# A change to a kernel

A Trainium2 kernel in raw Bass. Each change is traced through the code before it is run; then its result is given, and at the end why.

## The inputs

From the reference program:

~~~python
kernel_name = 'mk_gnn_preln_d4_gnn_r8_3448a7'
~~~

The reference program's inputs, by name, type and shape:

~~~text
x: float32 [12500, 16]
src: int32 [412500]
dst: int32 [412500]
edge_attr_16: float32 [412500, 16]
edge_attr_6: float32 [412500, 6]
edge_attr_8: float32 [412500, 8]
edge_type_90: int32 [412500]
edge_weight: float32 [412500]
node_vec1: float32 [12500, 1]
L0_gnn_weight: float32 [16]
L0_gnn_self_loop_weight: float32 []
L1_gnn_W_msg_tp: float32 [16, 8, 16]
L1_gnn_W_msg_lin: float32 [16, 16]
L1_gnn_W_upd_tp: float32 [16, 16, 16]
L1_gnn_W_upd_lin: float32 [16, 16]
L2_gnn_Ws: float32 [16, 16]
L2_gnn_Wa: float32 [1, 48]
L2_gnn_weight: float32 [30, 16, 16]
L2_gnn_w_comp: float32 [90, 30]
L3_gnn_kW1: float32 [6, 128]
L3_gnn_kb1: float32 [128]
L3_gnn_kW2: float32 [128, 128]
L3_gnn_kb2: float32 [128]
L3_gnn_kW3: float32 [128, 256]
L3_gnn_kb3: float32 [256]
L3_gnn_root_W: float32 [4, 16, 16]
L3_gnn_root_b: float32 [4, 16]
~~~

## The kernel

This version passes the check below. Parts that the changes do not touch are left out, as marked.

~~~python
from contextlib import ExitStack, contextmanager
import numpy as np
import concourse.bass as bass
from concourse import mybir
F32 = mybir.dt.float32
I32 = mybir.dt.int32
BF16 = mybir.dt.bfloat16
F16 = mybir.dt.float16
F8 = mybir.dt.float8e4
ALU = mybir.AluOpType
ACT = mybir.ActivationFunctionType
AX = mybir.AxisListType.X
P = 128
N = 12500
E = 412500
D = 16
NQ = -(-N // P)
NP_ = P * NQ
C = 12
G = 4
# ... lines 21 to 26 stand in the diff
DD = D * D
CHUNKS = T // C
CE = C * P
CW = C + 1
TURN_GROUPS = HALVES * GROUPS
GE = G * P
RELS = 90
BASES = 30
KDIM = 128
EDIM = 6
EDGE8 = 8
DEPTH = 4
LN_EPS = 1e-5
OWNERS = P // D
RANGE = NP_ // OWNERS
BANK = 4
RCOLS = RANGE // BANK
KT = -(-RANGE // P)
PIECES = 3
LAST = RANGE - (KT - 1) * P
NEAR = KT // 2
SHARES = tuple(tuple(range(g * KT // GROUPS, (g + 1) * KT // GROUPS)) for g in range(GROUPS))
PLACE_SHIFT = 2.0 ** -12
HOT_SLOPE = 2.0 ** 22
HOT_IS = 2.0 ** -5
ADDED = 8
HOT = C - ADDED
BLOCKS = -(-NQ // 8)
FILL = 14
ROUND = 1.5 * 2.0 ** 23
class Chain:
    def __init__(self, eng, sem, base=0):
        self.eng, self.sem, self.base, self.n = eng, sem, base, 0
    def step(self, ins):
        ins.then_inc(self.sem, 1)
        self.n += 1
        self.eng.wait_ge(self.sem, self.base + self.n)
def unique(nc, name):
    return f"{name}_{nc.next_id()}"
@contextmanager
def phase(nc, *names):
    sems = [nc.alloc_semaphore(unique(nc, n)) for n in names]
    with nc.Block() as block:
        yield (block, *sems)
    nc.clear_and_free_semaphores(sems)
    nc.all_engine_barrier()
def blockwise(b):
    places = min(8, NQ - 8 * b)
    return b * 128, places, places * D
def bcast(ap, axis, n):
    v = ap.unsqueeze(axis)
    return v.broadcast_to([n if k == axis else s for k, s in enumerate(v.shape)])
def build(nc, a, out):
    with ExitStack() as ctx:
        def sb(name, shape, dt=F32, where=ctx):
            return where.enter_context(nc.sbuf_tensor(unique(nc, name), shape, dt))
        def ps(name, shape, where, dt=F32):
            return where.enter_context(nc.psum_tensor(unique(nc, name), shape, dt))
        def dram(name, shape, dt=F32):
            return nc.dram_tensor(name, shape, dt).ap()
        table16 = dram("table16", (NP_, D))
        table32 = dram("table32", (NP_, 2 * D))
        sums16 = dram("sums16", (EP + P, D))
        sums32 = dram("sums32", (EP + P, 2 * D))
        scattered = dram("scattered", (NP_, D))
        added = [dram(f"added{y}", (NP_ + P, D)) for y in range(ADDED)]
        place_row = dram("place_row", (EP + 2 * CE,))
        range_row = dram("range_row", (EP + 2 * CE,), F16)
        starts = dram("starts", (EP + NP_, D))
        rel_flat = dram("rel_flat", (D * RELS * D,))
        type_row = dram("type_row", (EP,), F16)
        kept = [dram(f"kept{b}", (TURNS * GROUPS, P, G * DD)) for b in range(HALVES)]
        x = sb("x", [P, NQ * D])
        h = sb("h", [P, NQ * D])
        agg = sb("agg", [P, NQ * 2 * D])
        tmp = sb("tmp", [P, NQ * D])
# ... lines 103 to 172 left out
def constants(nc, a, SB):
# ... lines 174 to 193 left out
    with ExitStack() as ctx:
        ii = ctx.enter_context(nc.sbuf_tensor(unique(nc, "iota_i32"), [P, RANGE], I32))
        with phase(nc, "zeroed", "loaded", "iota_made", "dve_step") as (block, zeroed, loaded, iota_made, dve_step):
            @block.gpsimd
            def _(pool):
                pool.iota(ii[:, :], pattern=[[1, RANGE]], base=0, channel_multiplier=0).then_inc(iota_made, 1)
                pool.wait_ge(dve_step, 3)
                pool.iota(ii[:, 0:1], pattern=[[0, 1]], base=0, channel_multiplier=1).then_inc(iota_made, 1)
            @block.sync
            def _(sp):
                for dst, src in loads:
                    sp.dma_start(dst, src).then_inc(loaded, 16)
# ... lines 206 to 210 left out
            def _(dve):
# ... lines 212 to 219 left out
                c = Chain(dve, dve_step)
# ... lines 221 to 232 left out
def destinations(nc, a, SB):
# ... lines 234 to 243 left out
    with ExitStack() as ctx:
# ... lines 245 to 254 left out
        with phase(nc, "loaded", "blocks_in", "diag_made", "row_made", "falls_made", "total_made", "dve_step") as (
                block, loaded, blocks_in, diag_made, row_made, falls_made, total_made, dve_step):
            @block.scalar
            def _(act):
                for dst, src in blocks:
                    act.dma_start(dst, src).then_inc(blocks_in, 16)
                act.wait_ge(blocks_in, 16 * len(blocks))
            @block.sync
            def _(sp):
                sp.dma_start(ti[:, :], a["dst"]).then_inc(loaded, 16)
# ... lines 265 to 271 left out
            def _(dve):
                c = Chain(dve, dve_step)
# ... lines 274 to 306 left out
def source_places(nc, a, SB):
    with ExitStack() as ctx:
# ... lines 309 to 311 left out
        with phase(nc, "loaded", "dve_step") as (block, loaded, dve_step):
# ... lines 313 to 316 left out
            def _(dve):
                c = Chain(dve, dve_step)
# ... lines 319 to 321 left out
def rows_and_weights(nc, a, SB):
    with ExitStack() as ctx:
# ... lines 324 to 336 left out
        with phase(nc, "rows_in", "types_in", "types_made", "rows_made", "rows_stored", "basis_in", "rep_made", "rel_summed",
                   "rel_copied", "rel_stored", "rel_back_in", "dve_step") as (
                block, rows_in, types_in, types_made, rows_made, rows_stored, basis_in, rep_made, rel_summed,
                rel_copied, rel_stored, rel_back_in, dve_step):
# ... lines 341 to 367 left out
                for k in range(3):
                    pe.matmul(p_vec[:, k * D:(k + 1) * D], war[:, k, :], ws[:, :], start=True, stop=True)
                mm = pe.matmul(p_col[:, :], wsr[:, :, :].rearrange("d o f -> d (o f)"), wa[:, 0:1], start=True, stop=True)
                mm.then_inc(rel_summed, 1)
            @block.vector
            def _(dve):
                c = Chain(dve, dve_step)
                dve.wait_ge(basis_in, 64)
                dve.tensor_copy(war[:, :, :], bcast(wa[:, :], 2, P)).then_inc(rep_made, 1)
                dve.tensor_copy(wsr[:, :, :], bcast(ws[:, :], 1, OWNERS)).then_inc(rep_made, 1)
                dve.wait_ge(rows_in, 16)
                c.step(dve.tensor_copy(key[:, :], ti[:, :]))
                dve.wait_ge(rel_summed, 1)
                dve.tensor_copy(made[:, :, :].rearrange("r i o -> r (i o)"), p_rel[:, :]).then_inc(rel_copied, 1)
                dve.tensor_copy(SB["wvec"][:, :], p_vec[:, :])
                dve.tensor_copy(SB["fold_rel"][:, D:D + 1], p_col[:, :])
                split_index(dve, c, key[:, :], RANGE, own[:, :], key[:, :], tf[:, :])
                c.step(dve.tensor_scalar(key[:, :], key[:, :], PLACE_SHIFT, None, ALU.add))
                dve.tensor_copy(range16[:, :], own[:, :]).then_inc(rows_made, 1)
                dve.wait_ge(types_in, 16)
                dve.tensor_copy(types16[:, :], types_i[:, :]).then_inc(types_made, 1)
                dve.wait_ge(rel_back_in, 16)
                for k in range(PIECES):
                    part = SB["wrel"][:, k, :].rearrange("r (o i) -> r i o", i=D)
                    c.step(dve.tensor_copy(part, back[:, :, :]))
                    if k < PIECES - 1:
                        c.step(dve.tensor_tensor(back[:, :, :], back[:, :, :], part, ALU.subtract))
def norm_by_vector(dve, c, SB, var_made, root_made):
    x3, h3, tmp3, stat = SB["x3"], SB["h3"], SB["tmp3"], SB["stat"]
    mean, var, root, inv = (stat[:, k, :] for k in range(4))
    c.step(dve.tensor_reduce(mean, x3, AX, ALU.add))
    c.step(dve.tensor_scalar(mean, mean, 1.0 / D, None, ALU.mult))
    c.step(dve.tensor_tensor(tmp3, x3, bcast(mean, 2, D), ALU.subtract))
    c.step(dve.tensor_tensor(h3, tmp3, tmp3, ALU.mult))
    c.step(dve.tensor_reduce(var, h3, AX, ALU.add))
    dve.tensor_scalar(var, var, 1.0 / D, LN_EPS, ALU.mult, ALU.add).then_inc(var_made, 1)
    dve.wait_ge(root_made, 1)
    c.step(dve.reciprocal(inv, root))
    c.step(dve.tensor_tensor(tmp3, tmp3, bcast(inv, 2, D), ALU.mult))
    c.step(dve.tensor_scalar(h3, tmp3, 0.0, None, ALU.max))
def norm_by_scalar(act, SB, var_made, root_made):
    act.wait_ge(var_made, 1)
    act.activation(SB["stat"][:, 2, :], SB["stat"][:, 1, :], ACT.Sqrt).then_inc(root_made, 1)
def layernorm(nc, SB):
    with phase(nc, "var_made", "root_made", "dve_step") as (block, var_made, root_made, dve_step):
        @block.vector
        def _(dve):
            norm_by_vector(dve, Chain(dve, dve_step), SB, var_made, root_made)
        @block.scalar
        def _(act):
            norm_by_scalar(act, SB, var_made, root_made)
def store_table(nc, rows, table):
    with phase(nc, "stored") as (block, stored):
        @block.sync
        def _(sp):
            sp.dma_start(table.rearrange("(p q) f -> p (q f)", p=P), rows[:, :]).then_inc(stored, 16)
            sp.wait_ge(stored, 16)
@contextmanager
def when(eng, SB, only_unsorted):
    if only_unsorted:
        unsorted = eng.value_load(SB["unsorted"][0:1, 0:1], min_val=0, max_val=1)
        with eng.If(unsorted > 0):
            yield
    else:
        yield
def turns(eng, body):
    body(0, True)
    with eng.Fori(1, TURNS) as i:
        body(i, False)
def rounds(eng, body):
    for k in range(RING):
        body(k, k, 0, k)
    whole = (CHUNKS - RING + 1) // RING
    with eng.Fori(1, whole) as q:
        for r in range(RING):
# ... lines 443 to 453 stand in the diff
    X = {"weighted": 4, "relational": C // 4, "kernel_net": 0, "kernel_kept": 4}[kind]
    FW = D + 1 if kind == "relational" else D
    fold = SB["fold_rel"] if kind == "relational" else SB["fold"]
    XH = -(-X // 4)
    XC = X * P // max(XH, 1)
    J0 = C - X
    AHEAD = 1 if kind == "relational" else 2
    XE = X * P
    EARLY = RING - 1
    copies = kind != "kernel_net"
    sums = SB["sums32"] if F == 32 else SB["sums16"]
    sums_v = sums[0:EP, :].rearrange("(p t) f -> p (t f)", p=P)
    contw = SB["contw"]
    tail = SB["tail"]
    with ExitStack() as ctx:
        def sb(name, shape, dt=F32):
            return ctx.enter_context(nc.sbuf_tensor(unique(nc, name), shape, dt))
        def ps(name, shape):
            return ctx.enter_context(nc.psum_tensor(unique(nc, name), shape, F32))
        src_at = sb("src_at", [P, T], I32)
        idx = sb("idx", [P, RING, C], I32)
        got = sb("got", [P, RING, C * W])
        msg = sb("msg", [P, HALVES, F, CW])
        mask = sb("mask", [P, HALVES, F, CW])
        run = sb("run", [P, HALVES, F, CW])
        outb = sb("outb", [P, HALVES, C, F])
        if X:
            tparts = sb("tparts", [P, PIECES, KT, P], BF16)
            place_b = sb("place_b", [P, HALVES, XE])
            range_b = sb("range_b", [P, HALVES, XE], F16)
            place_hot = sb("place_hot", [P, HALVES, KT, XE], F8)
            picked = sb("picked", [P, XE])
            in_place = [ps(f"in_place{k}", [P, XH * 512])[:, :].rearrange("p (h e) -> p h e", h=XH)[:, :, 0:XC] for k in range(HALVES)]
            in_row = [ps(f"in_row{k}", [P, 512])[:, 0:X * FW] for k in range(HALVES)]
            whole = SB["rows"][:, 0:KT * P].rearrange("p (t c) -> p t c", t=KT)
            table_v = table.rearrange("(o r) f -> r o f", o=OWNERS)[:, :, 0:D]
        if kind == "weighted":
            weights = sb("weights", [P, T])
            hist = ps("hist", [P, 512])[:, 0:NQ]
            ohp = sb("ohp", [P, HALVES, C, P], BF16)
            ohq = sb("ohq", [P, HALVES, C, NQ], BF16)
        if kind in ("relational", "kernel_net"):
            prod = sb("prod", [P, 2, G * DD])
        if kind == "kernel_kept":
            prod = sb("prod", [P, C * DD])
            rows_p = [ps(f"rows_p{k}", [P, 512])[:, 0:J0 * W] for k in range(HALVES)]
            w_in = sb("w_in", [P, HALVES, GROUPS, G * DD])
        elif kind != "weighted":
            wmat = [ps(f"wmat{k}", [P, G * DD]) for k in range(2)]
        if kind == "relational":
            types = sb("types", [RELS, HALVES, CE], F16)
            onehot = sb("onehot", [RELS, HALVES, CE], BF16)
            attr = sb("attr", [P, HALVES, C * D])
            eprod = sb("eprod", [P, C * D])
            esum = sb("esum", [P, C])
            emix = sb("emix", [P, C])
        if kind == "kernel_net":
            attr = sb("attr", [EDIM, HALVES, CE])
            h1p = [ps(f"h1p{k}", [P, GE]) for k in range(2)]
            h2p = [ps(f"h2p{k}", [P, GE]) for k in range(2)]
            h1 = sb("h1", [KDIM, 2, GE])
            h2 = sb("h2", [KDIM, 2, GE])
            wcopy = sb("wcopy", [P, GROUPS, G * DD])
        names = ["weights_in", "first_in", "src_in", "idx_made", "got_in0", "got_in1", "got_in2", "got_in3",
                 "got_used0", "got_used1", "got_used2", "got_used3", "attr_in0", "attr_in1",
                 "attr_used0", "attr_used1", "w_made", "w_used", "h1_made", "h1_ready", "h2_made", "h2_ready",
                 "hot_made", "hot_used", "out_made", "stored0", "stored1", "dve_step", "run_cleared", "turn_open", "fetch_open",
                 "place_in0", "place_in1", "range_in0", "range_in1", "places_hot", "in_place_made", "picked_made", "in_row_made", "fetched",
                 "added_clear", "kept0", "kept1", "kept2", "kept3", "mask_made", "scanned", "cleared", "w_copied", "rows_made", "whole_clear", "near_in", "far_in", "whole_step", "near_parts", "far_parts",
                 "w_in0", "w_in1", "w_in2", "w_in3", "w_in4", "w_in5", "w_in6", "w_in7"]
        with phase(nc, *names) as (block, *sems):
            S = dict(zip(names, sems))
            got_in, got_used = ([S[f"{n}{r}"] for r in range(RING)] for n in ("got_in", "got_used"))
            attr_in, attr_used, stored, place_in, range_in = (
                [S[f"{n}0"], S[f"{n}1"]] for n in ("attr_in", "attr_used", "stored", "place_in", "range_in"))
            kept_out = [S[f"kept{n}"] for n in range(GROUPS)]
            w_landed = [S[f"w_in{n}"] for n in range(HALVES * GROUPS)]
            w_made, w_used, dve_step, out_made = S["w_made"], S["w_used"], S["dve_step"], S["out_made"]
            @block.sync
            def _(sp):
                def load_whole():
                    for t in range(0, NEAR, 2):
                        sp.dma_start(whole[:, t, :].rearrange("r (o f) -> r o f", o=OWNERS), table_v[t * P:(t + 1) * P, :, :]).then_inc(S["near_in"], 16)
                    for t in range(NEAR, KT - 1, 2):
                        sp.dma_start(whole[:, t, :].rearrange("r (o f) -> r o f", o=OWNERS), table_v[t * P:(t + 1) * P, :, :]).then_inc(S["far_in"], 16)
                    sp.wait_ge(S["whole_clear"], 1)
                    for s in range(PIECES):
                        sp.dma_start(whole[s * LAST:(s + 1) * LAST, KT - 1, :].rearrange("r (o f) -> r o f", o=OWNERS),
                                     table_v[(KT - 1) * P:RANGE, :, :]).then_inc(S["far_in"], 16)
                def load(k, r, q, at):
                    i, b = q * (RING // HALVES) + r // HALVES, r % HALVES
                    first = at is not None and at < HALVES
                    if not first:
                        if kind in ("relational", "kernel_net"):
                            sp.wait_ge(attr_used[b], i)
                    if kind == "relational":
                        sp.dma_start(attr[:, b, :], a["edge_attr_16"][:, bass.ts(k, C * D)]).then_inc(attr_in[b], 16)
                        sp.dma_start(types[:, b, :], SB["type_row"][bass.ts(k, CE)].partition_broadcast(RELS)).then_inc(attr_in[b], 16)
                    if kind == "kernel_net":
                        sp.dma_start(attr[:, b, :], a["edge_attr_6"][:, bass.ts(k, CE)]).then_inc(attr_in[b], 16)
                    if kind == "kernel_kept":
                        for g in range(GROUPS):
                            if not first:
                                sp.wait_ge(w_used, k * 2 - (1 if g < GROUPS - 1 else 0))
                            sp.dma_start(w_in[:, b, g, :], SB["kept"][b][bass.ds(i * GROUPS + g, 1), :, :].rearrange("k p w -> (k p) w")).then_inc(w_landed[b * GROUPS + g], 16)
                    if X and (at is None or at + AHEAD < CHUNKS):
                        sp.wait_ge(S["places_hot"], k + AHEAD)
                        sp.wait_ge(S["picked_made"], k + AHEAD)
                        if at is None or at + AHEAD + 1 < CHUNKS:
                            load_places(k + AHEAD + 1, (b + AHEAD + 1) % HALVES)
                        load_ranges(k + AHEAD, (b + AHEAD) % HALVES)
                    if kind == "kernel_net" and (at is None or at >= 1):
                        keep(k - 1, 1 - b, i + b - 1)
                    if not first:
                        store(k - HALVES, b)
                    if kind == "weighted" and at is not None and at >= CHUNKS - ADDED // 2:
                        clear_added(2 * (CHUNKS - 1 - at), 2 * (CHUNKS - at))
                def clear_added(y0, y1):
                    for y in range(y0, y1):
                        sp.dma_start(SB["added"][y][0:NP_, :].rearrange("(p n t) f -> p n (t f)", p=P, t=FILL),
                                     bcast(SB["zero_b"][:, 0:2 * FILL * D].bitcast(F32), 1, NQ // FILL)).then_inc(S["added_clear"], 16)
                        sp.dma_start(SB["added"][y][NP_:NP_ + P, :], SB["zero_b"][:, 0:2 * D].bitcast(F32)).then_inc(S["added_clear"], 16)
                def keep(k, b, i):
                    for g in range(GROUPS):
                        sp.wait_ge(S["w_copied"], k * GROUPS + g + 3)
                        sp.dma_start(SB["kept"][b][bass.ds(i * GROUPS + g, 1), :, :].rearrange("k p w -> (k p) w"),
                                     wcopy[:, g, :]).then_inc(kept_out[g], 16)
                def load_places(k, b):
                    sp.dma_start(place_b[:, b, :], SB["place_row"][bass.ds(k * CE + J0 * P, XE)].partition_broadcast(P)).then_inc(place_in[b], 16)
                def load_ranges(k, b):
                    sp.dma_start(range_b[:, b, :], SB["range_row"][bass.ds(k * CE + J0 * P, XE)].partition_broadcast(P)).then_inc(range_in[b], 16)
                def store(k, b):
                    sp.wait_ge(out_made, k + 1)
                    sp.dma_start(sums_v[:, bass.ts(k, C * F)], outb[:, b, :, :].rearrange("p j f -> p (j f)")).then_inc(stored[b], 16)
                sp.dma_start(src_at[:, 0:EARLY * C], a["src"][:, 0:EARLY * C]).then_inc(S["first_in"], 16)
                sp.dma_start(src_at[:, EARLY * C:T], a["src"][:, EARLY * C:T]).then_inc(S["src_in"], 16)
                if kind == "weighted":
                    sp.dma_start(weights[:, :], a["edge_weight"]).then_inc(S["weights_in"], 16)
                if X:
                    load_places(0, 0)
                    load_places(1, 1)
                    for k in range(AHEAD):
                        load_ranges(k, k)
                    load_whole()
                    if AHEAD == 2:
                        sp.wait_ge(S["places_hot"], 1)
                        load_places(2, 0)
                rounds(sp, load)
                if kind == "kernel_net":
                    keep(CHUNKS - 1, 1, TURNS - 1)
                    for g in range(GROUPS):
                        sp.wait_ge(kept_out[g], CHUNKS * 16)
                for b in range(HALVES):
                    store(CHUNKS - HALVES + b, b)
                for b in range(HALVES):
                    sp.wait_ge(stored[b], 16 * TURNS)
                if kind == "weighted":
                    sp.wait_ge(S["added_clear"], 16 * 2 * ADDED)
            @block.gpsimd
            def _(pool):
                def chunk(k, r, q, at):
                    if at is None or at >= RING:
                        if kind == "kernel_kept":
                            pool.wait_ge(S["rows_made"], k - RING + 1)
# ... lines 618 to 625 stand in the diff
                def in_place_sums(b, shares, opening=False):
                    for q in shares:
                        for t in SHARES[q]:
                            if opening and t == NEAR:
                                pe.wait_ge(S["far_parts"], 1)
                            for s in range(PIECES if t < KT - 1 else 1):
                                for h in range(XH):
                                    mm = pe.matmul(in_place[b][:, h, :], tparts[:, s, t, :], place_hot[:, b, t, h * XC:(h + 1) * XC],
                                                   start=(t == 0 and s == 0), stop=(t == KT - 1))
                        if q == GROUPS - 1:
                            mm.then_inc(S["in_place_made"], 1)
                def in_row_sums(k, b, at=None):
                    if kind == "kernel_kept":
                        if at != 0:
                            pe.wait_ge(w_used, k * 2)
                    else:
                        pe.wait_ge(S["fetched"], k + 1)
                    pe.wait_ge(S["picked_made"], k + 2)
                    for j in range(X):
                        mm = pe.matmul(in_row[b][:, j * FW:(j + 1) * FW], picked[:, j * P:(j + 1) * P], fold[:, :], start=True, stop=True)
                    mm.then_inc(S["in_row_made"], 1)
                def fetch_ahead(k, b, at):
                    if at is None or at + 2 < CHUNKS:
                        pe.wait_ge(S["places_hot"], k + 3)
                        pe.wait_ge(S["picked_made"], k + 2)
                        pe.sem_inc(S["fetch_open"], 1)
                        in_place_sums(b, range(GROUPS))
                    if at is None or at + 1 < CHUNKS:
                        in_row_sums(k + 1, 1 - b)
                def whole_turns(body):
                    with pe.Fori(0, TURNS - 1) as i:
                        for b in range(HALVES):
                            body(i * HALVES + b, b, None)
                    for b in range(HALVES):
                        body(CHUNKS - HALVES + b, b, CHUNKS - HALVES + b)
                if X:
                    pe.wait_ge(S["near_parts"], 1)
                    for b in range(AHEAD):
                        pe.wait_ge(S["places_hot"], b + 1)
                        in_place_sums(b, range(GROUPS), opening=b == 0)
                    if AHEAD == 2:
                        in_row_sums(0, 0, 0)
                if kind == "weighted":
                    pe.matmul(hist[:, :], SB["zero_b"][:, 0:P], SB["zero_b"][:, 0:NQ], start=True, stop=False, skip_group_check=True)
                    def weighted_chunk(k, b, at):
                        fetch_ahead(k, b, at)
                        pe.wait_ge(S["hot_made"], k + 1)
                        for j in range(C):
                            mm = pe.matmul(hist[:, :], ohp[:, b, j, :], ohq[:, b, j, :], start=False, stop=False, skip_group_check=True)
                        mm.then_inc(S["hot_used"], 1)
                    whole_turns(weighted_chunk)
                    return
                def matrices(s, s2, weights, moving_parts):
                    pe.wait_ge(S["w_copied"] if kind == "kernel_net" else w_used, s + 1)
                    for j in range(G):
                        for m, moving in enumerate(moving_parts):
                            mm = pe.matmul(wmat[s2][:, j * DD:(j + 1) * DD], weights[:, j * P:(j + 1) * P], moving,
                                           start=(m == 0), stop=(m == len(moving_parts) - 1))
                    mm.then_inc(w_made, 1)
                if kind == "relational":
                    def relational_chunk(k, b, at):
                        pe.wait_ge(S["hot_made"], k + 1)
                        more = at is None or at + 1 < CHUNKS
                        for g in range(GROUPS):
                            if g == 0 and more:
                                pe.wait_ge(S["places_hot"], k + 2)
                            matrices(k * GROUPS + g, (b * GROUPS + g) % 2, onehot[:, b, g * GE:(g + 1) * GE],
                                     [SB["wrel"][:, m, :] for m in range(PIECES)])
                            if g == 1:
                                in_row_sums(k, b)
                            if more:
                                in_place_sums(1 - b, (g,))
                    whole_turns(relational_chunk)
                    return
                if kind == "kernel_kept":
# ... lines 701 to 728 left out
            def _(act):
# ... lines 730 to 750 left out
                def spread_mask(k, b, first):
                    if not first:
                        act.wait_ge(S["scanned"], k - 1)
                    act.activation(mask[:, b, :, :], bcast(contw[:, bass.ts(k, CW)], 1, F), ACT.Copy).then_inc(S["mask_made"], 1)
                def turn_out(k, b, i, first):
# ... lines 756 to 758 left out
                    act.activation(outb[:, b, :, :].rearrange("p j f -> p f j"), run[:, b, :, 1:CW], ACT.Copy).then_inc(out_made, 1)
                def rows_over(k, b, r, q, first):
                    act.wait_ge(got_in[r], (q + 1) * (16 * J0))
                    if not first:
                        act.wait_ge(w_used, k * 2 - 1)
                    act.activation(rows_p[b], got[:, r, 0:J0 * W], ACT.Copy).then_inc(S["rows_made"], 1)
# ... lines 765 to 774 left out
                def chunk(k, r, q, at):
                    i, b = q * (RING // HALVES) + r // HALVES, r % HALVES
# ... lines 777 to 788 left out
                    if kind == "kernel_kept" and (at is None or at + 1 < CHUNKS):
                        rows_over(k + 1, 1 - b, (r + 1) % RING, q + (r + 1) // RING, at == 0)
# ... lines 791 to 813 left out
            def _(dve):
# ... lines 815 to 817 left out
                dve.memset(run[:, 1, :, :], 0.0).then_inc(S["run_cleared"], 1)
                dve.wait_ge(S["run_cleared"], 1)
                if kind != "weighted":
                    dve.sem_inc(w_used, 2)
                if kind == "kernel_net":
                    for n in ("h1_ready", "h2_ready", "h2_made", "w_made", "w_copied"):
                        dve.sem_inc(S[n], 2)
                def hot_relations(k, i, b, at):
# ... lines 826 to 828 left out
                    dve.tensor_scalar(onehot[:, b, :], types[:, b, :], SB["iota_col"][0:RELS, 0:1], None, ALU.is_equal).then_inc(S["hot_made"], 1)
                def hot_places(i, b, first):
                    k = i * HALVES + b
                    if not first:
                        dve.wait_ge(S["hot_used"], i * HALVES + (b - 1))
                    for j in range(C):
                        t = bass.ds(k * C + j, 1)
                        dve.tensor_scalar(ohp[:, b, j, :], SB["iota_b"][:, :], SB["srange"][:, t], None, ALU.is_equal)
                        ins = dve.tensor_scalar(ohq[:, b, j, :], SB["iota_b"][:, 0:NQ], SB["splace"][:, t], None, ALU.is_equal)
                    ins.then_inc(S["hot_made"], 1)
                def next_idx(k, r, q, at):
                    if at is None or at >= RING:
                        dve.wait_ge(got_in[r], q * (16 * J0))
                    dve.tensor_copy(idx[:, r, :], src_at[:, bass.ts(k, C)]).then_inc(S["idx_made"], 1)
# ... lines 843 to 850 left out
                def fetch(k, b, r):
                    rows_x = got[:, r, J0 * W:C * W].rearrange("p (j f) -> p j f", f=W)
# ... lines 853 to 858 left out
                def scan(k, b, first):
                    dve.wait_ge(S["mask_made"], k + 1)
                    if not first:
                        dve.wait_ge(out_made, k - 1)
# ... lines 863 to 865 left out
                def idx_ahead(k, r, q, at):
                    if at is None or at + EARLY < CHUNKS:
                        next_idx(k + EARLY, (r + EARLY) % RING, q + (r + EARLY) // RING, None if at is None else at + EARLY)
                def message_columns(b, j0, tiles):
                    return msg[:, b, 0:D, 1 + j0:1 + j0 + tiles].rearrange("p o j -> p j o")
                def weighted_chunk(k, r, q, at):
                    i, b = q * (RING // HALVES) + r // HALVES, r % HALVES
                    first = at is not None and at < HALVES
                    c = Chain(dve, dve_step, base=k * 2)
                    rows_v = got[:, r, :].rearrange("p (j f) -> p j f", f=W)
# ... lines 876 to 882 left out
                    dve.wait_ge(got_in[r], (q + 1) * (16 * J0))
                    c.step(dve.tensor_tensor(msg[:, b, :, 1:CW], rows_v.rearrange("p j f -> p f j"), bcast(weights[:, bass.ts(k, C)], 1, F), ALU.mult))
                    dve.sem_inc(got_used[r], 1)
                    scan(k, b, first)
                    assert c.n == 2, c.n
                def kept_chunk(k, r, q, at):
                    i, b = q * (RING // HALVES) + r // HALVES, r % HALVES
                    first = at is not None and at < HALVES
                    c = Chain(dve, dve_step, base=k * 3)
                    near, far = J0, X
# ... lines 893 to 897 left out
                    dve.tensor_tensor(prod_v[:, 0:near, :, :], w_v[:, 0:near, :, :],
                                      bcast(rows_p[b].rearrange("p (j f) -> p j f", f=W), 2, D), ALU.mult).then_inc(w_used, 1)
# ... lines 900 to 913 left out
                def matrix_chunk(k, r, q, at):
                    i, b = q * (RING // HALVES) + r // HALVES, r % HALVES
                    first = at is not None and at < HALVES
                    c = Chain(dve, dve_step, base=k * per_chunk)
                    rows_v = got[:, r, :].rearrange("p (j f) -> p j f", f=W)
                    s0 = i * TURN_GROUPS + b * GROUPS
                    idx_ahead(k, r, q, at)
                    if kind == "kernel_net":
                        c.step(dve.tensor_copy(mask[:, b, :, :], bcast(contw[:, bass.ts(k, CW)], 1, F)))
# ... lines 923 to 927 left out
                    dve.wait_ge(got_in[r], (q + 1) * (16 * J0))
                    def product(g):
                        s2 = (b * GROUPS + g) % 2
                        if kind == "kernel_net":
# ... lines 932 to 934 left out
                            elif b:
# ... lines 936 to 965 left out
                    dve.sem_inc(got_used[r], 1)
                    dve.sem_inc(attr_used[b], 1)
# ... lines 968 to 971 left out
                    else:
# ... lines 973 to 975 left out
                        dve.sem_inc(S["scanned"], 1)
                        if not first:
                            dve.wait_ge(stored[b], i * 16)
                        dve.tensor_copy(outb[:, b, :, :].rearrange("p j f -> p f j"), run[:, b, :, 1:CW]).then_inc(out_made, 1)
# ... lines 980 to 1007 left out
                if X:
                    split_table()
                    dve.sem_inc(S["fetched"], 2)
                    dve.sem_inc(S["picked_made"], 1)
# ... lines 1012 to 1020 left out
                if kind == "weighted":
                    dve.wait_ge(S["hot_used"], TURNS * HALVES)
                    dve.tensor_copy(SB["inv_deg"][:, :], hist[:, :])
def node_slots(nc, SB):
    deg, node_at, stat = SB["inv_deg"], SB["node_at"], SB["stat"]
    incl, has, t2 = stat[:, 0, :], stat[:, 1, :], stat[:, 2, :]
    with ExitStack() as ctx:
# ... lines 1028 to 1030 left out
        with phase(nc, "scanned", "offset", "dve_step") as (block, scanned, offset, dve_step):
# ... lines 1032 to 1036 left out
            def _(dve):
                c = Chain(dve, dve_step)
# ... lines 1039 to 1054 left out
def first_rows(nc, a, SB, table):
    with ExitStack() as ctx:
        head_at = ctx.enter_context(nc.sbuf_tensor(unique(nc, "head_at"), [P, C], I32))
        with phase(nc, "at_in", "head_in", "placed") as (block, at_in, head_in, placed):
            @block.sync
            def _(sp):
                sp.dma_start(head_at[:, :], a["dst"][:, 0:C]).then_inc(at_in, 16)
            @block.gpsimd
            def _(pool):
                for q in range(NQ):
                    pool.indirect_dma_start(
                        out=SB["starts"], out_offset=bass.IndirectOffsetOnAxis(ap=SB["first_at"][:, q:q + 1], axis=0),
                        in_=SB["h"][:, q * D:(q + 1) * D], in_offset=None).then_inc(placed, 16)
                pool.wait_ge(at_in, 16)
                pool.indirect_dma_start(
                    out=SB["head"][:, :], out_offset=None, in_=table,
                    in_offset=bass.IndirectOffsetOnAxis(ap=head_at[:, 0:1], axis=0)).then_inc(head_in, 16)
                pool.wait_ge(placed, 16 * NQ)
                pool.wait_ge(head_in, 16)
def rows_unsorted(nc, a, SB, table):
    starts_v = SB["starts"][0:EP, :].rearrange("(p t) f -> p (t f)", p=P)
    parts_v = table.rearrange("(o r) f -> r o f", o=OWNERS)
    dst_flat = a["dst_row"].rearrange("p t -> (p t)")
    FOURS = T // G
    with ExitStack() as ctx:
# ... lines 1080 to 1093 left out
        with phase(nc, "zeroed", "table_in", "key_in", "hot_made", "placed", "picked_made", "rows_made", "found_made", "stored", "dve_step") as (
                block, zeroed, table_in, key_in, hot_made, placed, picked_made, rows_made, found_made, stored, dve_step):
# ... lines 1096 to 1100 left out
            def _(sp):
                def turn(k, first):
                    if not first:
                        sp.wait_ge(hot_made, k)
                    sp.dma_start(key_i[:, :], dst_flat[bass.ts(k, GE)].partition_broadcast(P)).then_inc(key_in, 16)
                    sp.wait_ge(found_made, k + 1)
                    sp.dma_start(starts_v[:, bass.ts(k, G * D)], found[:, :]).then_inc(stored, 16)
# ... lines 1108 to 1115 left out
            def _(pe):
                def turn(k, first):
                    pe.wait_ge(hot_made, k + 1)
# ... lines 1119 to 1130 left out
            def _(dve):
                def turn(k, first):
                    c = Chain(dve, dve_step, base=k * 4 + 2 * PIECES - 1)
# ... lines 1134 to 1138 left out
                    ins.then_inc(hot_made, 1)
# ... lines 1140 to 1147 left out
                with when(dve, SB, True):
                    dve.memset(whole[:, KT - 1, :], 0.0).then_inc(zeroed, 1)
                    dve.wait_ge(table_in, 16 * KT)
                    c = Chain(dve, dve_step)
# ... lines 1152 to 1157 left out
def edge_pass_scatter(nc, a, SB):
    SPLITS = 3
    with ExitStack() as ctx:
# ... lines 1161 to 1179 left out
        before = agg_b[:, HALVES * ADDED * P:(HALVES + 1) * ADDED * P].rearrange("p (y q) -> p y q", y=ADDED)
# ... lines 1181 to 1195 left out
        names = ["attr_in0", "attr_in1", "st_in0", "st_in1", "src_in0", "src_in1", "turned", "mask_made", "filled", "repeated", "xrep_made", "outer_made",
                 "msg_made", "silu_made", "cut", "spread_made", "hot_made", "scattered", "same_made", "same_summed", "rows_made",
                 "dve_step", "turn_open", "lower_made", "taken_out", "turned_p", "turned_s", "out_stored", "out_back",
                 "table_in0", "table_in1", "table_in2", "table_in3", "table_taken"] + [f"added{y}" for y in range(ADDED)]
        with ExitStack() as pctx:
# ... lines 1201 to 1206 left out
            with phase(nc, *names) as (block, *sems):
# ... lines 1208 to 1221 left out
                def _(sp):
                    def load(k, b, i, at):
                        if at is None or at >= HALVES:
                            sp.wait_ge(S["turned"], k - 1)
                        sp.dma_start(st[:, b, :], starts_v[:, bass.ts(k, C * D)]).then_inc(st_in[b], 16)
                        if at is None or at >= HALVES:
                            sp.wait_ge(S["outer_made"], (k - 1) * GROUPS)
                        sp.dma_start(attr[:, b, :], bcast(a["edge_attr_8"][:, bass.ts(k, CE)], 0, D)).then_inc(attr_in[b], 16)
                        if at is None or at >= HALVES:
                            sp.wait_ge(S["same_made"], k - 1)
                        sp.dma_start(src_b[:, b, :], src_flat[bass.ds(k * CE + HOT * P, ADDED * P)].partition_broadcast(P)).then_inc(src_in[b], 16)
# ... lines 1233 to 1252 left out
                def _(pool):
                    def add(k, b, i, at):
                        pool.wait_ge(S["rows_made"], k + 1)
                        half = ADDED // 2
                        for tables in (range(0, half), range(half, ADDED)):
# ... lines 1258 to 1260 left out
                            pool.sem_inc(S["turn_open"], 1)
                            for y in tables:
                                pool.indirect_dma_start(
                                    out=SB["added"][y], out_offset=bass.IndirectOffsetOnAxis(ap=add_idx[:, b, y:y + 1], axis=0),
                                    in_=add_rows[:, b, y * D:(y + 1) * D], in_offset=None, compute_op=ALU.add).then_inc(added[y], 16)
# ... lines 1266 to 1269 left out
                def _(pe):
# ... lines 1271 to 1289 left out
                    def scatter(k, b, j):
                        if j == 0:
                            pe.wait_ge(S["spread_made"], k + 1)
                        pe.wait_ge(S["hot_made"], k * HOT + j + 1)
# ... lines 1294 to 1335 left out
                def _(act):
                    def take_starts(k, b, i, at):
# ... lines 1338 to 1341 left out
                        act.activation(mask[:, b, :, :], bcast(contw[:, bass.ts(k, CW)], 1, D), ACT.Copy).then_inc(S["mask_made"], 1)
# ... lines 1343 to 1363 left out
                def _(dve):
                    dve.tensor_scalar(lower[:, :], SB["iota_row"][:, :], SB["iota_col"][:, 0:1], None, ALU.is_lt).then_inc(S["lower_made"], 1)
                    dve.wait_ge(S["lower_made"], 1)
                    def fill(k, b, c, at):
# ... lines 1368 to 1377 left out
                        dve.sem_inc(S["filled"], 1)
# ... lines 1379 to 1385 left out
                    def cut(k, b, c, at):
# ... lines 1387 to 1395 left out
                        dve.sem_inc(S["cut"], 1)
                    def spread_out(k, b, c, at):
                        if at is None or at >= HALVES:
                            dve.wait_ge(S["scattered"], k - 1)
                        c.step(dve.tensor_tensor(owner[:, :, :], bcast(SB["srange"][:, bass.ds(k * C, HOT)], 1, OWNERS),
# ... lines 1401 to 1407 left out
                        dve.sem_inc(S["spread_made"], 1)
                    def places(k, b, tiles):
                        for j in tiles:
                            dve.tensor_scalar(hot[:, b, j, :], SB["iota_place"][:, :], SB["splace"][:, bass.ds(k * C + j, 1)],
                                              None, ALU.is_equal).then_inc(S["hot_made"], 1)
                    def first_of_same(k, b, i, c, at):
                        last_tiles = bass.ds(k * C + HOT, ADDED)
# ... lines 1415 to 1418 left out
                        dve.sem_inc(S["same_made"], 1)
# ... lines 1420 to 1432 left out
                    def turn(k, b, i, at):
                        c = Chain(dve, S["dve_step"], base=4 + (k - 1) * (PREPARE + 2) if at is None or at >= 1 else 4)
# ... lines 1435 to 1457 left out
                    c = Chain(dve, S["dve_step"])
# ... lines 1459 to 1462 left out
                    c = Chain(dve, S["dve_step"], base=4 + (k - 1) * (PREPARE + 2) + PREPARE)
# ... lines 1464 to 1482 left out
def settle(nc, a, SB, sums, F, kind, table, depth=None):
# ... lines 1484 to 1493 left out
    with ExitStack() as ctx:
# ... lines 1495 to 1515 left out
        with phase(nc, "carried", "fix_spread", "fix_summed", "fix_copied", "all_in", "root_turned_p", "root_turned_s", "root_mapped", "root_taken",
                   "fixed", "scaled", "added_up", "made", "table_stored", "var_made", "root_made", "norm_step", "loaded", "spread_made", "hot_made", "hot_used", "dve_step", "summed", "turned_p", "turned_s", "stored", "back") as (
                block, carried, fix_spread, fix_summed, fix_copied, all_in, root_turned_p, root_turned_s, root_mapped, root_taken,
                fixed, scaled, added_up, made, table_stored, var_made, root_made, norm_step, loaded, spread_made, hot_made, hot_used, dve_step, summed, turned_p, turned_s, stored, back):
            @block.gpsimd
            def _(pool):
                for q in range(NQ):
                    pool.indirect_dma_start(
                        out=agg[:, q * F:(q + 1) * F], out_offset=None, in_=sums,
                        in_offset=bass.IndirectOffsetOnAxis(ap=SB["node_at"][:, q:q + 1], axis=0)).then_inc(all_in, 16)
# ... lines 1526 to 1542 left out
            def _(sp):
                def part_sums(part):
                    def load(k, first):
                        if part or not first:
                            sp.wait_ge(hot_used, (part * CHUNKS + k) * C)
                        src = sums[0:EP, :].rearrange("(p t) f -> p t f", p=P)
                        sp.dma_start(msg[:, :, :], src[:, bass.ts(k, C), part * D:(part + 1) * D]).then_inc(loaded, 16)
                        sp.dma_start(keys_i[:, :], a["dst"][:, bass.ts(k, C)]).then_inc(loaded, 16)
# ... lines 1551 to 1563 left out
                if table is None:
                    return
                if kind == "kernel":
                    for n in range(2):
                        cols = slice(n * HALF * D, (n + 1) * HALF * D)
                        sp.wait_ge(made, n + 1)
                        sp.dma_start(table.rearrange("(p q) f -> p (q f)", p=P)[:, cols], h[:, cols]).then_inc(table_stored, 16)
                    sp.wait_ge(table_stored, 32)
                else:
                    sp.wait_ge(made, 1)
                    sp.dma_start(table.rearrange("(p q) f -> p (q f)", p=P), h[:, :]).then_inc(table_stored, 16)
                    sp.wait_ge(table_stored, 16)
            @block.tensor
            def _(pe):
                def part_sums(part):
                    def scatter(k, first):
                        pe.wait_ge(spread_made, part * CHUNKS + k + 1)
                        for j in range(C):
                            pe.wait_ge(hot_made, (part * CHUNKS + k) * C + j + 1)
# ... lines 1583 to 1586 left out
                            mm.then_inc(hot_used, 1)
# ... lines 1588 to 1617 left out
            def _(dve):
                def part_sums(part):
                    def prepare(k, first):
                        n = part * CHUNKS + k
                        c = Chain(dve, dve_step, base=n * 11)
# ... lines 1623 to 1639 left out
                        dve.sem_inc(spread_made, 1)
                        for j in range(C):
                            if part or not (first and j < HOTS):
                                dve.wait_ge(hot_used, n * C + (j - HOTS + 1))
                            dve.tensor_scalar(hot[:, j % HOTS, :], SB["iota_place"][:, :], place[:, j:j + 1],
                                              None, ALU.is_equal).then_inc(hot_made, 1)
                        assert c.n == 11, c.n
                    chunks(dve, prepare)
                    dve.wait_ge(hot_used, (part + 1) * CHUNKS * C)
# ... lines 1649 to 1702 left out
                dve.sem_inc(made, 1)
def node_update_1(nc, SB):
# ... lines 1705 to 1708 left out
    with ExitStack() as ctx:
# ... lines 1710 to 1718 left out
        with phase(nc, "turned", "turn_taken", "mapped", "map_taken", "w_made", "w_used", "reduced", "silu_made",
                   "back", "back_taken", "out_made", "out_taken", "added_up") as (
                block, turned, turn_taken, mapped, map_taken, w_made, w_used, reduced, silu_made,
                back, back_taken, out_made, out_taken, added_up):
# ... lines 1723 to 1725 left out
            def _(pe):
# ... lines 1727 to 1749 left out
                def map_out(n):
                    c0, places, w = blockwise(n)
                    pe.wait_ge(back_taken, n + 1)
                    pe.matmul(p2[:, P:P + w], usT[0:w, n % 2, :], SB["bd_out"][0:w, 0:w], start=True, stop=True).then_inc(out_made, 1)
# ... lines 1754 to 1770 left out
            def _(act):
# ... lines 1772 to 1789 left out
                def take_back(n):
                    c0, places, w = blockwise(n)
                    act.wait_ge(back, n + 1)
                    if n >= 2:
                        act.wait_ge(out_made, n - 1)
# ... lines 1795 to 1808 left out
            def _(dve):
                def add_out(n):
                    c0, places, w = blockwise(n)
                    dve.wait_ge(out_made, n + 1)
# ... lines 1813 to 1835 left out
def relation_rows(nc, SB):
    h3, tmp3, rows3, stat, wvec = SB["h3"], SB["tmp3"], SB["rows3"], SB["stat"], SB["wvec"]
    with phase(nc, "dve_step") as (block, dve_step):
        @block.vector
        def _(dve):
            c = Chain(dve, dve_step)
# ... lines 1842 to 1864 left out
def layout(inputs):
# ... lines 1866 to 1875 left out
    out = {
        "x": np.concatenate([a["x"], np.zeros((NP_ - N, D), a["x"].dtype)]),
        "src": edges(a["src"], N),
        "dst": edges(a["dst"], N),
# ... lines 1880 to 1891 left out
        "dst_row": np.ascontiguousarray(edges(a["dst"], N).T).reshape(P, T),
# ... lines 1893 to 1922 left out
~~~

## The check

Each version is built for the chip and then run in the instruction-level simulator with its race detector on. The run must end, and the outputs must be finite and agree with the reference within bounds. A version can fail by a data race, a semaphore race, a deadlock, NaN or inf, wrong values, a read of memory that it has not written, or a refusal by the build. The simulator fills memory that was never written with NaN and refuses most reads of bytes that still belong to an earlier tile. The race detector takes semaphore waits and drains, with what follows from them, as order. Queue order serves between TensorE's matmuls and transposes, except in the row-tile case below; on another engine it does not order a compute instruction's write after an earlier compute instruction's read, whatever the distance. It also counts as data races, when nothing orders them, two engines on one PSUM bank and 32-partition quadrant, reads included; two matmuls from different row tiles of one tiling mode into one bank and quadrant; and two Pool instructions in which different Q7 cores both read or both write the same 16 partitions, the cores being counted from each operand's start partition. A wait on an engine's compute instruction covers its earlier compute instructions. Most reads of SBUF or PSUM bytes last written under another tensor's name are refused, padding included.

## Change 1, to the kernel above

~~~diff
--- before.py
+++ after.py
@@ -21,6 +21,7 @@
 GROUPS = C // G
 HALVES = 2
 RING = 4
+FLIGHT = 4
 T = -(-E // (P * C * HALVES)) * C * HALVES
 EP = P * T
 TURNS = T // (C * HALVES)
@@ -443,11 +444,6 @@
             body(q * RING + r, r, q, None)
     for k in range(whole * RING, CHUNKS):
         body(k, k % RING, k // RING, k)
-def gather_chunk(pool, dst, width, table, idx, done, tiles=C):
-    for j in range(tiles):
-        pool.indirect_dma_start(
-            out=dst[:, j * width:(j + 1) * width], out_offset=None, in_=table,
-            in_offset=bass.IndirectOffsetOnAxis(ap=idx[:, j:j + 1], axis=0)).then_inc(done, 16)
 def edge_pass(nc, a, SB, kind, table):
     W = 32 if kind == "relational" else 16
     F = 32 if kind == "relational" else 16
@@ -618,8 +614,17 @@
                         else:
                             pool.wait_ge(got_used[r], q)
                     pool.wait_ge(S["idx_made"], k + 1)
-                    pool.sem_inc(S["turn_open"], 1)
-                    gather_chunk(pool, got[:, r, :], W, table, idx[:, r, :], got_in[r], J0)
+                    rows_before = (r - 1) % RING
+                    q_before = q + (r - 1) // RING
+                    for j in range(J0):
+                        if j >= FLIGHT:
+                            pool.wait_ge(got_in[r], q * (16 * J0) + 16 * (j - FLIGHT + 1))
+                        elif at is None or at >= 1:
+                            pool.wait_ge(got_in[rows_before], q_before * (16 * J0) + 16 * (J0 - FLIGHT + j + 1))
+                        pool.sem_inc(S["turn_open"], 1)
+                        pool.indirect_dma_start(
+                            out=got[:, r, j * W:(j + 1) * W], out_offset=None, in_=table,
+                            in_offset=bass.IndirectOffsetOnAxis(ap=idx[:, r, j:j + 1], axis=0)).then_inc(got_in[r], 16)
                 rounds(pool, chunk)
             @block.tensor
             def _(pe):
~~~

### Trace

**Step 1. The diff, hunk by hunk.**
- Hunk 1 adds the constant `FLIGHT = 4`.
- Hunk 2 deletes `gather_chunk`, which issued `tiles` indirect gathers back to back, each with `then_inc(done, 16)`.
- Hunk 3 is Pool's `chunk` in `edge_pass`. The gather loop is inlined, with a wait on `got_in[r]` or `got_in[rows_before]` before each gather except the first four of chunk 0. `S["turn_open"]` now goes up once per gather instead of once per chunk. Buffers touched: `got`, `idx`. Semaphores touched: `got_in0..3`, `turn_open`.

**Step 2. Does anything else need the deleted function?**
The printed calls are one: `gather_chunk(pool, got[:, r, :], W, table, idx[:, r, :], got_in[r], J0)`, which is itself replaced. The other Pool gathers (`first_rows`, `settle`) call `indirect_dma_start` directly. Lines left out could hold another call; the printed ones do not.

**Step 3. Are the new gather operands the same bytes?**
Before: `dst = got[:, r, :]`, then `dst[:, j * width:(j + 1) * width]` with width `W`. Now: `got[:, r, j * W:(j + 1) * W]`. Before: `idx[:, r, :]` then column `j:j + 1`. Now: `idx[:, r, j:j + 1]`. For `r = 2, j = 5, W = 16`, both write columns 80..95 of slot 2 and read index 5. The operands are identical, and the number of increments per chunk stays J0 times 16.

**Step 4. Sizes.**
E / (128·12·2) = 134.3, so `TURNS` = 135, T = 3240 and `CHUNKS` = 270. J0 = C − X: weighted 12 − 4 = 8, relational 12 − 3 = 9, kernel_net 12, kernel_kept 8. In every kind J0 > FLIGHT, so both branches of the new code are live. `rounds` runs k = 0..3 unrolled, then q = 1..65 dynamic with r = 0..3 (whole = 267 // 4 = 66), then k = 264..269.

**Step 5. Can a new wait never be met?**
Chunk 0 (r = 0, q = 0, at = 0): for j = 0..3 the `elif at is None or at >= 1` is false, so there is no wait. At j = 4 the wait is `got_in[0] >= 16`, with gathers 0..3 already issued, worth up to 64. At j = 7 it is `>= 64`, with 112 issued.
Chunk 1 (r = 1, q = 0): `rows_before` = 0 and `q_before` = 0 + 0 // 4 = 0. Weighted, j = 0: `got_in[0] >= 16·(8 − 4 + 0 + 1)` = 80; j = 3: 128. All 128 are issued.
Chunk 4 (r = 0, q = 1): `rows_before` = (−1) % 4 = 3 and `q_before` = 1 + (−1) = 0, so j = 0 waits `got_in[3] >= 80`, which chunk 3 supplies.
Middle chunk, q = 30, r = 2: `got_in[1] >= 30·128 + 80`, supplied by chunk 121.
Last chunk, k = 269, r = 1, q = 67: `got_in[0] >= 67·128 + 80`, supplied by chunk 268.
Every target is covered by gathers issued earlier on Pool, and gathers need nothing further from Pool. There is no cycle.

**Step 6. Do the consumers still see the right counts?**
DVE waits `got_in[r], (q + 1) * (16 * J0)` before reading the rows, which is the full count of all gathers issued so far on that semaphore. Refill of slot r is held by `got_used[r]` or `rows_made`. So at those waits every increment outstanding on `got_in[r]` has to land, and none from a later chunk can be in flight. `next_idx` waits `q * (16 * J0)`, again a full total. Data ordering for `got` and `idx` is therefore unchanged.

**Step 7. Who can meet the new partial wait?**
The new line is `pool.wait_ge(got_in[r], q * (16 * J0) + 16 * (j - FLIGHT + 1))`. Take weighted chunk 0, j = 4. Gathers 0, 1, 2 and 3 are in flight together, and each adds 16 to `got_in[0]`. The threshold is 16. The intention is "gather 0 has landed". The value 16 can be made of gather 0's sixteen increments, or all from gather 1, or four from each.
Does anything order gather 0's completion before gather 1's? Both run on Pool's descriptor queue, but the Trainium skill's DMA page says descriptors of one queue only start in order, and that nothing orders DMAs across the 16 engines. It also warns that when two in-flight DMAs share one semaphore, a wait can pass on the later one's early increments, and asks for one semaphore per in-flight slot.
Four gathers share one semaphore here, and no wait precedes the first four. So different increments can meet this wait. At j = 5 the threshold is 32, with gathers 0..4 possibly in flight: the same situation.

**Step 8. The cross-chunk wait.**
Chunk 1, j = 0: `got_in[0] >= 80`, while gathers 4..7 of chunk 0 may still be pending. The wait at j = 7 of chunk 0 was `>= 64`, so four gathers' worth may be outstanding, and 80 may come from any of them. The same ambiguity arises. Only j = 3, threshold 128, is a full total. The ambiguity recurs in every chunk and every kind.

**Step 9. Does the ambiguity harm data?**
The partial waits only throttle Pool. Each gather writes its own columns of `got`, and the readers use the full totals of step 6. No wrong value or data race follows; the fault is in the semaphore wait itself, which the check counts separately. The printed code otherwise splits semaphores where DMAs overlap: `first_in`/`src_in`, `w_in0..7`, `added{y}`, `kept0..3`.

**Step 10. `turn_open` counts.**
It rises by J0 per chunk, at most 270·12 = 3240 in one phase. No printed line waits on it; the lines left out are not guessed at. Does the increment remove the ambiguity? No: it follows the wait on Pool and says nothing about which gather landed.

**Step 11. Build rules.**
The thresholds in the dynamic loop are expressions in `q` of the same form as the old `q` waits, with `q + (r - 1) // RING` adding −1 or 0. No new memory is allocated.

**Step 12. Weighing.**
Operands, totals and progress hold. What remains is the partial wait on `got_in[0]` at 16 with four gathers outstanding, met in the very first chunk of any edge pass on every schedule the detector considers. The expected result is a semaphore race. The remaining doubt is whether the detector treats gathers of one Pool queue as completing in order, in which case the version would pass.

Verdict before the run: it fails with a semaphore race (chance of passing: 17 in 100).

### Result

The version failed with a semaphore race.

~~~text
SemaphoreRace: Pool (I-863) waits for semaphore $104 got_in0_590 >= 16, which can be met by Pool (I-849) (incremented it to 16) and also by Pool (I-861) (incremented it to 64): on hardware the wait may pass after either.
~~~

## Trying a fix

Step 7 found it. `got_in0_590` is `got_in[0]`, and I-863 is Pool's wait in chunk 0 at `j = 4`, for 16. I-849 and I-861 fit gathers 0 and 3, the 64 being all four. Step 8's wait has the same slip; both need full totals.

~~~diff
--- before.py
+++ after.py
@@ -618,8 +618,8 @@
                     q_before = q + (r - 1) // RING
                     for j in range(J0):
-                        if j >= FLIGHT:
-                            pool.wait_ge(got_in[r], q * (16 * J0) + 16 * (j - FLIGHT + 1))
-                        elif at is None or at >= 1:
-                            pool.wait_ge(got_in[rows_before], q_before * (16 * J0) + 16 * (J0 - FLIGHT + j + 1))
+                        if j > 0 and j % FLIGHT == 0:
+                            pool.wait_ge(got_in[r], q * (16 * J0) + 16 * j)
+                        elif j == 0 and (at is None or at >= 1):
+                            pool.wait_ge(got_in[rows_before], (q_before + 1) * (16 * J0))
                         pool.sem_inc(S["turn_open"], 1)
                         pool.indirect_dma_start(
~~~

Each wait now counts every increment issued so far on its semaphore, and later gathers are issued by Pool after it, so none can stand in. At most four gathers stay in flight, in groups of 4, 4 and the rest: 8, 9 or 12 per chunk. All targets are supplied by gathers already issued, so no deadlock follows. Readers keep their totals. The remaining risk is the larger `turn_open` count, or a second fault in lines left out. Chance of passing: 90 in 100.

The patched version passed the check.

The run confirms that full totals at the start of each group clear the race; the patched version was not run on a chip. At most four gathers stay in flight, but more order is added than a throttle needs: gather 4 waits for 0..3, and each chunk's first gather for the whole previous chunk, so the sliding window is lost.

## Why change 1 failed

The check's rule on semaphore races decides: a wait must not be one that different increments can meet. It is the semaphore side of the Trainium skill's DMA page, by which DMAs in flight on one semaphore mix their increments.

The unthrottled kernel also put J0 gathers on one semaphore, but its printed waits ask for full totals, which need every gather.

On a chip the wait really is ambiguous, but it only paces Pool. Every printed reader of `got` waits for a full total, so no data harm follows (not run).

The trace in hindsight. The forecast was right, and step 7 decided it. One phrase there is false: "no wait precedes the first four"; `pool.wait_ge(S["idx_made"], k + 1)` precedes them, and what is missing is a wait between them. Its "all from gather 1" also goes too far: each DMA engine's increment is strongly ordered after that engine's earlier writes, and all 16 engines post one for each gather, so gather 1's sixteen cannot land before gather 0's; a mix of the two over the engines is enough to reach 16. Step 6 names DVE alone for the row reads; in `kernel_kept` the printed wait is ScalarE's, in `rows_over`. The other recounted numbers hold: 270 chunks, thresholds 80 and 128, 3240 for `turn_open`. The result settles the doubt in step 12: the detector does not treat these gathers as completing in order. That step's "any edge pass on every schedule" goes beyond the message, which reports one wait. Step 9 overstates the kernel's habit: it says the code otherwise splits semaphores where DMAs overlap, but `near_in`, `attr_in[b]`, `all_in` and `got_in[r]` itself each serve several DMAs issued with no wait between them. Step 8's cross-chunk ambiguity is not what the message reports; the patched version asks for the previous chunk's full total there, so no run tested that wait alone. Step 2 and step 10 rested partly on left-out lines.

To carry over. When a wait on a DMA completion semaphore asks for less than the DMAs on that semaphore can add, look at each DMA that the threshold does not count. It is safe if its increment is ordered after the wait, or after the increments that the wait counts. If it is ordered after neither, as with gathers in flight together, it can meet the wait, even from one queue.
